# A change to a kernel

A Trainium2 kernel in Tile for eight cores. Each change is traced through the code before it is run; then its result is given, and at the end why.

## The inputs

From the reference program:

~~~python
kernel_name = 'mk_decoder_postln_d1_seqx_r4_31ab53'
~~~

The reference program's inputs, by name, type and shape, before any split over the cores:

~~~text
x: bfloat16 [4, 512, 512]
ctx_2048: bfloat16 [4, 512, 512]
L0_attn_ln_g: bfloat16 [512]
L0_attn_ln_b: bfloat16 [512]
L0_attn_Wq: bfloat16 [512, 512]
L0_attn_bq: bfloat16 [512]
L0_attn_Wk: bfloat16 [512, 512]
L0_attn_bk: bfloat16 [512]
L0_attn_Wv: bfloat16 [512, 512]
L0_attn_bv: bfloat16 [512]
L0_attn_Wo: bfloat16 [512, 512]
L0_attn_bo: bfloat16 [512]
L0_ffn_router_weight: bfloat16 [512, 64]
L0_ffn_gate_proj: bfloat16 [64, 512, 192]
L0_ffn_up_proj: bfloat16 [64, 512, 192]
L0_ffn_down_proj: bfloat16 [64, 192, 512]
~~~

## The kernel

This version passes the check below.

~~~python
import numpy as np
import concourse.bass as bass
import concourse.tile as tile
from concourse import mybir
BF = mybir.dt.bfloat16
F16 = mybir.dt.float16
F32 = mybir.dt.float32
I32 = mybir.dt.int32
U32 = mybir.dt.uint32
ALU = mybir.AluOpType
AF = mybir.ActivationFunctionType
AX = mybir.AxisListType.X
GROUPS = [list(range(8))]
NEG = -1.0e9
SCALE = 1.0 / float(np.sqrt(32.0))
def input_shard_spec():
    b = ("core_a", "core_b")
    e = ("core_a", "core_b", "hbm")
    return {
        "x": (b, None, None),
        "ctx_2048": (b, None, None),
        "L0_ffn_gate_proj": (e, None, None),
        "L0_ffn_up_proj": (e, None, None),
        "L0_ffn_down_proj": (e, None, None),
    }
def _consts():
    p = np.arange(128)
    ident = np.eye(128)
    tri = np.where(p[None, :] <= p[:, None], 0.0, NEG)
    ustrict = (p[:, None] < p[None, :]) * 1.0
    ones = np.ones((128, 128))
    cb = np.concatenate([ident, tri, ustrict, ones], axis=1)
    iotas = np.tile(np.repeat(np.arange(16.0), 8), 16)[None, :].repeat(128, 0)
    rowp1 = np.zeros((128, 16, 8))
    for bb in range(4):
        for blk in range(4):
            a = 0 if blk < 2 else 1
            h = {0: 0, 1: 1, 2: 1, 3: 0}[blk]
            rowp1[:, bb * 4 + blk, :] = (a * 1024 + (2 * bb + h) * 128 + p + 1)[:, None]
    rmat = ((p[:, None] // 8) % 8 == p[None, :] // 16) * 1.0
    emask = np.zeros((128, 8, 2))
    emask[p, p % 8, p // 64] = 1.0
    lomask = (np.arange(16)[None, :] == (p % 16)[:, None]) * 1.0
    ch = np.concatenate([iotas, rowp1.reshape(128, 128), rmat, emask.reshape(128, -1), lomask], axis=1)
    trash = np.tile(2049.0 + p[:, None] + 128.0 * np.arange(2)[None, :], (1, 8))
    return cb.astype(np.float32), ch.astype(np.float32), trash.astype(np.float32)
def kernel(tc, ins, outs):
    nc = tc.nc
    out = outs[0]
    cb_np, ch_np, trash_np = _consts()
    aux = np.zeros((8, 3, 16, 768), np.float32)
    aux[:, 0, :, 256:768] = 1.0
    aux[:, 1, :, 384:512] = 1.0
    aux[:, 2, :, 640:768] = 1.0
    for c in range(8):
        aux[c, 1, :, 0:128] = NEG if c % 2 == 0 else 0.0
        aux[c, 2, :, 128:256] = 0.0 if c % 2 == 0 else NEG
    import ml_dtypes
    cb_d = nc.inline_tensor(cb_np, name="cst_b")
    ch_d = nc.inline_tensor(ch_np, name="cst_h")
    tr_d = nc.inline_tensor(trash_np, name="cst_t")
    ax_d = nc.inline_tensor(aux.astype(ml_dtypes.bfloat16), name="cst_a")
    import contextlib
    with contextlib.ExitStack() as es:
        W = es.enter_context(tc.sbuf_pool(name="w", bufs=1))
        wk = es.enter_context(tc.sbuf_pool(name="wk", bufs=2))
        es_at = contextlib.ExitStack()
        AT = es_at.enter_context(tc.sbuf_pool(name="at", bufs=1))
        ps = es.enter_context(tc.psum_pool(name="ps", bufs=1))
        def pa(name, shape=(128, 512), dt=F32):
            return ps.tile(list(shape), dt, tag="a", bufs=3, name=name)
        def pb(name, shape=(128, 512), dt=F32):
            return ps.tile(list(shape), dt, tag="b", bufs=3, name=name)
        def py(name):
            return ps.tile([128, 512], F32, tag="y", bufs=1, name=name)
        om = ps.tile([128, 512], F32, tag="o", bufs=1, name="om")
        EV = mybir.EngineType
        es_m = contextlib.ExitStack()
        es_m.enter_context(tc.manual_schedule(engines={EV.PE}))
        es_e = contextlib.ExitStack()
        es_e.enter_context(tc.manual_schedule(engines={EV.DVE, EV.Activation, EV.Pool, EV.SP}))
        wu = W.tile([128, 512], BF, name="wu")
        nc.vector.memset(wu[:], 0.0)
        half = W.tile([128, 4], F32, name="half")
        nc.vector.memset(half[:], -0.5)
        pid = nc.sync.partition_id()
        pidg = nc.gpsimd.partition_id()
        h = pid % 2
        blk = [h * 128, (1 - h) * 128, (3 - h) * 128, (2 + h) * 128]
        xk = AT.tile([128, 4, 512], BF, name="xk")
        for i in range(4):
            xd = nc.sync.dma_start(out=xk[:, i, :], in_=ins["x"][0, bass.ds(blk[i], 128), :])
        id32 = W.tile([128, 128], F32, name="id32")
        nc.scalar.dma_start(out=id32[:], in_=cb_d[:, 0:128])
        gb = W.tile([128, 2, 4], BF, name="gb")
        nc.scalar.dma_start(out=gb[:, 0, :], in_=ins["L0_attn_ln_g"][:].rearrange("(p k) -> p k", k=4))
        nc.scalar.dma_start(out=gb[:, 1, :], in_=ins["L0_attn_ln_b"][:].rearrange("(p k) -> p k", k=4))
        def wload(name, eng, pat="(p k) n -> p k n"):
            t = AT.tile([128, 4, 512], BF, tag=name, name=name)
            kw = {"k": 4} if "(p k)" in pat else {"m": 4}
            eng.dma_start(out=t[:], in_=ins[name][:, :].rearrange(pat, **kw))
            return t
        st1 = AT.tile([128, 16, 768], BF, name="st1")
        st2 = AT.tile([128, 16, 768], BF, name="st2")
        st2f = st2[:].rearrange("p h t -> p (h t)").bitcast(F32)
        cb = W.tile([128, 512], BF, name="cb")
        nc.gpsimd.dma_start(out=cb[:], in_=cb_d[:, :])
        ident, tri, ustr, ones = (cb[:, 128 * i:128 * (i + 1)] for i in range(4))
        st1f = st1[:].rearrange("p h t -> p (h t)").bitcast(F32)
        nc.gpsimd.memset(st1f[96:128, 0:2048], 0.0)
        brow = AT.tile([12, 128], BF, name="brow")
        for i, n in enumerate(("bq", "bk", "bv")):
            nc.sync.dma_start(out=brow[4 * i:4 * i + 4, :], in_=ins["L0_attn_" + n][:].rearrange("(m p) -> m p", m=4))
        wv = wload("L0_attn_Wv", nc.sync)
        wo = wload("L0_attn_Wo", nc.sync, "(m p) n -> p m n")
        borow = AT.tile([1, 512], BF, name="borow")
        nc.sync.dma_start(out=borow[:], in_=ins["L0_attn_bo"][:].rearrange("(o n) -> o n", o=1))
        ctx = AT.tile([128, 4, 512], BF, name="ctx")
        for i in range(4):
            nc.sync.dma_start(out=ctx[:, i, :], in_=ins["ctx_2048"][0, bass.ds(blk[i], 128), :])
        gbf = W.tile([128, 2, 4], F32, name="gbf")
        vh = AT.tile([128, 4, 16, 33], BF, name="vh")
        vl = AT.tile([128, 4, 16, 33], BF, name="vl")
        v2 = AT.tile([128, 4, 16, 33], BF, name="v2")
        pg = nc.dram_tensor("pg", [2304, 512], BF)
        xg = nc.dram_tensor("xg", [2048, 512], BF)
        def warm(n):
            for _ in range(n):
                nc.tensor.matmul(om[:, 392:512], wu[:, 0:128], wu[:, 0:120], start=True, stop=True)
        def ln_rs(mv):
            rs = wk.tile([128, 1], F32, tag="rs", bufs=8, name="rs")
            nc.gpsimd.tensor_scalar_add(rs[:], mv[:, 1:2], 1e-5)
            nc.gpsimd.tensor_tensor(rs[:], rs[:], half[:, 0:1], ALU.pow)
            return rs
        def ln_stats(y):
            st = wk.tile([128, 6], F32, tag="st", bufs=4, name="st")
            nc.vector.bn_stats(st[:], y)
            mv = wk.tile([128, 2], F32, tag="mv", bufs=8, name="mv")
            nc.vector.bn_aggr(mv[:], st[:])
            return mv, ln_rs(mv)
        def ln_apply(dst, y, mv, rs):
            nc.vector.tensor_scalar(dst, y, mv[:, 0:1], rs[:, 0:1], ALU.subtract, ALU.mult)
        warm(70)
        xn = AT.tile([128, 4, 512], F32, tag="A", name="xn")
        mv4 = wk.tile([128, 4, 2], F32, bufs=1, name="mv4")
        rs4 = wk.tile([128, 4], F32, bufs=1, name="rs4")
        nb4 = wk.tile([128, 4], F32, bufs=1, name="nb4")
        def stats4(i):
            st = wk.tile([128, 6], F32, tag="st", bufs=4, name="st")
            nc.vector.bn_stats(st[:], xk[:, i, :])
            nc.vector.bn_aggr(mv4[:, i, :], st[:])
        def rs_nb(i, n):
            r = rs4[:, i:i + n]
            nc.gpsimd.tensor_scalar_add(r, mv4[:, i:i + n, 1], 1e-5)
            nc.gpsimd.tensor_tensor(r, r, half[:, 0:n], ALU.pow)
        def nb_xn(i, n):
            nc.vector.scalar_tensor_tensor(nb4[:, i:i + n], mv4[:, i:i + n, 0], -1.0, rs4[:, i:i + n], ALU.mult, ALU.mult)
            for j in range(i, i + n):
                nc.scalar.activation(out=xn[:, j, :], in_=xk[:, j, :], func=AF.Identity, scale=rs4[:, j:j + 1], bias=nb4[:, j:j + 1])
        stats4(0)
        rs_nb(0, 1)
        stats4(1)
        nb_xn(0, 1)
        stats4(2)
        wkk = wload("L0_attn_Wk", nc.scalar)
        rs_nb(1, 2)
        stats4(3)
        rs_nb(3, 1)
        nb_xn(1, 2)
        wq = wload("L0_attn_Wq", nc.scalar)
        nb_xn(3, 1)
        nc.vector.tensor_copy(gbf[:], gb[:])
        bps = pa("bps", [128, 12], BF)
        nc.tensor.transpose(bps[:], brow[:], ident[0:12, 0:12])
        bcol = W.tile([128, 12], F32, name="bcol")
        nc.vector.tensor_copy(bcol[:], bps[:])
        cbp = om[:, 0:12]
        def bias(i, w_):
            for m in range(4):
                for k in range(4):
                    nc.tensor.matmul(cbp[:, 4 * i + m:4 * i + m + 1], w_[:, k, 128 * m:128 * (m + 1)], gb[:, 1, k:k + 1], start=(k == 0), stop=(k == 3))
        bias(2, wv)
        bv2 = W.tile([128, 2, 4], BF, name="bv2")
        nc.vector.tensor_tensor(bcol[:, 8:12], bcol[:, 8:12], cbp[:, 8:12], ALU.add)
        nc.vector.tensor_copy(bv2[:, 0, :], bcol[:, 8:12])
        nc.vector.tensor_tensor(bv2[:, 1, :], bcol[:, 8:12], bv2[:, 0, :], ALU.subtract)
        cps = ps.tile([128, 512], F32, tag="y", bufs=1, name="cps")
        def crow(ms):
            for m in ms:
                for f in range(2):
                    nc.tensor.matmul(cps[:], bv2[:, f, m:m + 1].to_broadcast([128, 128]), wo[:, m, :], start=(m == 0 and f == 0), stop=False)
            if 3 in ms:
                nc.tensor.matmul(cps[:], cb[0:1, 384:512], borow[:], start=False, stop=True)
        xh = AT.tile([128, 4, 512], BF, tag="B", name="xh")
        xl = AT.tile([128, 4, 512], BF, tag="C", name="xl")
        for k in range(4):
            tp = pa("tpx")
            for i in range(4):
                nc.tensor.transpose(tp[:, 128 * i:128 * (i + 1)], xn[:, i, k::4], id32[:])
            if k > 0:
                crow([[0, 1], [2], [3]][k - 1])
            nc.scalar.activation(out=xh[:, k, :], in_=tp[:], func=AF.Identity, scale=gbf[:, 0, k:k + 1])
            nc.vector.scalar_tensor_tensor(xl[:, k, :], tp[:], gbf[:, 0, k:k + 1], xh[:, k, :], ALU.mult, ALU.subtract)
        bias(0, wq)
        bias(1, wkk)
        nc.vector.tensor_tensor(bcol[:, 0:8], bcol[:, 0:8], cbp[:, 0:8], ALU.add)
        wr = W.tile([128, 4, 64], BF, name="wr")
        nc.scalar.dma_start(out=wr[:], in_=ins["L0_ffn_router_weight"][:, :].rearrange("(p k) n -> p k n", k=4))
        nc.gpsimd.memset(st1f[96:128, 2048:6144], 0.0)
        nc.gpsimd.dma_start(out=st1[96:99, :, :], in_=ax_d[bass.ds(pidg, 1), :, :, :].rearrange("o r h q -> (o r) h q"))
        nc.gpsimd.memset(vh[:, :, :, 32:33], 1.0)
        nc.gpsimd.memset(vl[:, :, :, 32:33], 0.0)
        dn = [AT.tile([128, 4, 768], BF, tag=f"D{i}", name=f"dn{i}") for i in range(3)]
        def own(t, k):
            return t[:, k, :].rearrange("p (a o t) -> p a o t", a=2, o=2)[:, :, 0, :]
        st1v = st1[:].rearrange("p (m r) t -> p m r t", r=4)
        for mp in range(2):
            ms = slice(2 * mp, 2 * mp + 2)
            for m in (2 * mp, 2 * mp + 1):
                kp, qp = pa("kp"), pb("qp")
                cols = slice(128 * m, 128 * (m + 1))
                for k in range(4):
                    nc.tensor.matmul(kp[:], wkk[:, k, cols], xh[:, k, :], start=(k == 0), stop=False)
                    nc.tensor.matmul(kp[:], wkk[:, k, cols], xl[:, k, :], start=False, stop=(k == 3))
                for k in range(4):
                    qo = qp[:, 0:256].rearrange("p (a t) -> p a t", a=2)
                    nc.tensor.matmul(qo, wq[:, k, cols], own(xh, k), start=(k == 0), stop=False)
                    nc.tensor.matmul(qo, wq[:, k, cols], own(xl, k), start=False, stop=(k == 3))
                nc.scalar.activation(out=dn[0][:, m, 256:768], in_=kp[:], func=AF.Identity, bias=bcol[:, 4 + m:5 + m])
                nc.vector.scalar_tensor_tensor(dn[1][:, m, 256:768], kp[:], bcol[:, 4 + m:5 + m], dn[0][:, m, 256:768], ALU.add, ALU.subtract)
                nc.gpsimd.tensor_copy(dn[2][:, m, 256:768], dn[0][:, m, 256:768])
                nc.scalar.activation(out=dn[0][:, m, 0:256], in_=qp[:, 0:256], func=AF.Identity, bias=bcol[:, m:m + 1])
                nc.vector.scalar_tensor_tensor(dn[2][:, m, 0:256], qp[:, 0:256], bcol[:, m:m + 1], dn[0][:, m, 0:256], ALU.add, ALU.subtract)
                nc.gpsimd.tensor_copy(dn[1][:, m, 0:256], dn[0][:, m, 0:256])
            for b3 in range(3):
                for r in range(4):
                    eng = (nc.sync, nc.gpsimd, nc.sync)[b3]
                    eng.dma_start(out=st1v[32 * b3:32 * b3 + 32, ms, r, :], in_=dn[b3][32 * r:32 * r + 32, ms, :])
        nc.gpsimd.memset(st2f[64:128, :], 0.0)
        nc.gpsimd.dma_start(out=st2[64:67, :, :], in_=ax_d[bass.ds(pidg, 1), :, :, :].rearrange("o r h q -> (o r) h q"))
        cT = AT.tile([128, 4, 512], BF, tag="D1", name="cT")
        st2v = st2[:].rearrange("p (m r) t -> p m r t", r=4)
        cdone = []
        def ctxt(m):
            tp = pb("tpc", [128, 512], BF)
            for i in range(4):
                nc.tensor.transpose(tp[:, 128 * i:128 * (i + 1)], ctx[:, i, 128 * m:128 * (m + 1)], ident)
            nc.scalar.copy(cT[:, m, :], tp[:])
            cdone.append(m)
            if len(cdone) == 4:
                for r in range(4):
                    for row in (0, 32):
                        nc.gpsimd.dma_start(out=st2v[row:row + 32, :, r, 256:768], in_=cT[32 * r:32 * r + 32, :, :])
        vps = {}
        def vproj(i, half_):
            if half_ == 0:
                vps[i] = pb("vp")
            vp = vps[i]
            for k in (0, 1) if half_ == 0 else (2, 3):
                nc.tensor.matmul(vp[:], xh[:, k, 128 * i:128 * (i + 1)], wv[:, k, :], start=(k == 0), stop=False)
                nc.tensor.matmul(vp[:], xl[:, k, 128 * i:128 * (i + 1)], wv[:, k, :], start=False, stop=(k == 3))
            if half_ == 1:
                vp3 = vp[:].rearrange("p (h d) -> p h d", h=16)
                nc.scalar.copy(vh[:, i, :, 0:32], vp3)
                nc.vector.tensor_tensor(vl[:, i, :, 0:32], vp3, vh[:, i, :, 0:32], ALU.subtract)
        nc.gpsimd.memset(v2[:, :, :, 32:33], 1.0)
        for i in range(4):
            nc.gpsimd.tensor_copy(v2[:, i, :, 0:32], ctx[:, i, :].rearrange("p (h d) -> p h d", h=16))
        gw = W.tile([128, 8, 4, 192], BF, name="gw")
        uw = W.tile([128, 8, 4, 192], BF, name="uw")
        d0 = W.tile([128, 8, 512], BF, name="d0")
        d1 = W.tile([128, 8, 512], BF, name="d1")
        gu1 = W.tile([128, 8, 4, 128], BF, name="gu1")
        ch = W.tile([128, 2336], F16, name="ch")
        trash = W.tile([128, 16], F32, name="trash")
        nc.gpsimd.dma_start(out=ch[:], in_=ch_d[:, :])
        nc.gpsimd.dma_start(out=trash[:], in_=tr_d[:, :])
        def g_load(q):
            e2 = slice(2 * q, 2 * q + 2)
            nc.sync.dma_start(out=gw[:, e2], in_=ins["L0_ffn_gate_proj"][e2, :, :].rearrange("e (p k) n -> p e k n", k=4))
            nc.gpsimd.tensor_copy(gu1[:, e2, :, 0:64], gw[:, e2, :, 128:192])
        def u_load(q):
            e2 = slice(2 * q, 2 * q + 2)
            nc.sync.dma_start(out=uw[:, e2], in_=ins["L0_ffn_up_proj"][e2, :, :].rearrange("e (p k) n -> p e k n", k=4))
            nc.gpsimd.tensor_copy(gu1[:, e2, :, 64:128], uw[:, e2, :, 128:192])
        def d_load(q):
            e4 = slice(4 * q, 4 * q + 4)
            nc.sync.dma_start(out=d0[:, e4], in_=ins["L0_ffn_down_proj"][e4, 0:128, :].rearrange("e p n -> p e n"))
            nc.sync.dma_start(out=d1[0:64, e4], in_=ins["L0_ffn_down_proj"][e4, 128:192, :].rearrange("e p n -> p e n"))
        def z_load(a, n):
            nc.sync.dma_start(out=pg[128 * a:128 * (a + n), :].rearrange("(a p) d -> p a d", p=128), in_=wu[:].unsqueeze(1).to_broadcast([128, n, 512]))
        nc.gpsimd.memset(d1[64:128, :, :], 0.0)
        paced = []
        for q in range(4):
            paced += [lambda q=q: g_load(q), lambda q=q: u_load(q)]
        paced += [lambda: d_load(0), lambda: d_load(1), lambda: z_load(0, 4), lambda: (z_load(4, 4), z_load(8, 10))]
        es_e.close()
        iotas = ch[:, 0:2048].rearrange("p (c s e) -> p c s e", c=16, s=16)
        rowp1, rmat = ch[:, 2048:2176], ch[:, 2176:2304]
        emask = ch[:, 2304:2320].rearrange("p (e b) -> p e b", e=8)
        lomask = ch[:, 2320:2336]
        class Attention:
            def __init__(self, sx, r0, vs, post):
                self.sx, self.r0, self.vs, self.post = sx, r0, vs, post
                self.nm, self.P = {}, {}
            def q(self, hd, a):
                return self.sx[:, hd, 128 * a:128 * a + 128]
            def k(self, hd, lo, hi):
                return self.sx[:, hd, 256 + lo:256 + hi]
            def p1(self, a, u):
                g, c = u // 4, u % 4
                if (a, g) not in self.nm:
                    self.nm[a, g] = wk.tile([128, 8 if a == 0 else 4], BF, tag=f"nm{a}", bufs=3, name="nm")
                xa = pa("s1")
                if a == 0:
                    for j in range(2):
                        hd = 2 * u + j
                        nc.tensor.matmul(xa[:, 256 * j:256 * j + 256], self.q(hd, 0), self.k(hd, 0, 256), start=True, stop=True)
                        nc.tensor.matmul(xa[:, 256 * j:256 * j + 128], ident, tri, start=False, stop=True, skip_group_check=True)
                    nc.vector.reduce_max(self.nm[a, g][:, 2 * c:2 * c + 2], xa[:].rearrange("p (j k) -> p j k", j=2), axis=AX, negate=True)
                else:
                    nc.tensor.matmul(xa[:], self.q(u, 1), self.k(u, 0, 512), start=True, stop=True)
                    nc.tensor.matmul(xa[:, 256:384], ident, tri, start=False, stop=True, skip_group_check=True)
                    nc.vector.reduce_max(self.nm[a, g][:, c:c + 1], xa[:], axis=AX, negate=True)
            def row(self, a, g):
                n = 8 if a == 0 else 4
                mt = om[0:n, 264:392]
                nc.tensor.matmul(mt, self.nm[a, g][:], ident, start=True, stop=True)
                mts = wk.tile([8, 128], BF, tag="mts", bufs=3, name="mts")
                nc.scalar.copy(mts[0:n, :], mt)
                rd = nc.sync.dma_start(out=self.sx[self.r0:self.r0 + 1, n * g:n * g + n, 128 * a:128 * a + 128], in_=mts[0:n, :])
                with tc.issue_after(rd.ins):
                    paced.pop(0)()
            def s2(self, a, u):
                tt = pb("s2")
                nk = 2 if a == 0 else 4
                for j in range(4 // nk):
                    hd = 4 // nk * u + j
                    for kb in range(nk):
                        c0 = 128 * (nk * j + kb)
                        nc.tensor.matmul(tt[:, c0:c0 + 128], self.k(hd, 128 * kb, 128 * kb + 128), self.q(hd, a), start=True, stop=True)
                        if kb == 2 * a:
                            nc.tensor.matmul(tt[:, c0:c0 + 128], tri, ident, start=False, stop=True, skip_group_check=True)
                t = AT.tile([128, 512], F16, tag="pT", bufs=10, name="pT")
                nc.scalar.activation(out=t[:], in_=tt[:], func=AF.Exp, scale=SCALE)
                self.P[a, u] = t
            def av(self, a, g):
                n, nk = (8, 2) if a == 0 else (4, 4)
                o0 = 0 if a == 0 else 132 * (g % 2)
                o = om[:, o0:o0 + 33 * n].rearrange("p (i d) -> p i d", i=n)
                for i in range(n):
                    src = self.P[a, 4 * g + 4 * i // n]
                    i2 = i % (n // 4)
                    c, tot = 0, nk * len(self.vs)
                    for kb in range(nk):
                        c0 = 128 * (nk * i2 + kb)
                        for v_ in self.vs:
                            nc.tensor.matmul(o[:, i, :], src[:, c0:c0 + 128], v_[:, kb, n * g + i, :], start=(c == 0), stop=(c == tot - 1))
                            c += 1
                rc = wk.tile([128, 8, 1], F32, tag="rc", bufs=2, name="rc")
                nc.vector.reciprocal(rc[:, 0:n], o[:, :, 32:33])
                aof = wk.tile([128, 256], F32, tag="aof", bufs=2, name="aof")
                nc.vector.tensor_tensor(aof[:, 0:32 * n].rearrange("p (i d) -> p i d", i=n), o[:, :, 0:32], rc[:, 0:n].to_broadcast([128, n, 32]), ALU.mult)
                self.post(a, g, aof[:, 0:32 * n])
        aoT = AT.tile([128, 4, 2, 2, 128], BF, tag="B", name="aoT")
        hls = {}
        def post1(a, g, aof):
            w_ = 256 if a == 0 else 128
            hl = wk.tile([128, 2, 256], BF, tag="hl", bufs=4, name="hl")
            nc.scalar.copy(hl[:, 0, 0:w_], aof)
            nc.vector.tensor_tensor(hl[:, 1, 0:w_], aof, hl[:, 0, 0:w_], ALU.subtract)
            for m in range(w_ // 128):
                hls[a, w_ // 128 * g + m] = hl[:, :, 128 * m:128 * m + 128]
        xr = AT.tile([128, 2, 512], F32, tag="L0_attn_Wk", name="xr")
        xrp = AT.tile([128, 2, 2, 512], BF, tag="L0_attn_Wq", name="xrp")
        def resid():
            for a in range(2):
                nc.vector.tensor_tensor(xr[:, a, :], cps[:], xk[:, 2 * a, :], ALU.add)
                nc.gpsimd.tensor_copy(xrp[:, a, 0, :], xr[:, a, :])
                nc.gpsimd.tensor_tensor(xrp[:, a, 1, :], xr[:, a, :], xrp[:, a, 0, :], ALU.subtract)
        yps = {}
        def aot(a, ms):
            tp = pb("tpo", [128, 4, 2, 128], BF)
            for i, m in enumerate(ms):
                for f in range(2):
                    nc.tensor.transpose(tp[:, i, f, :], hls[a, m][:, f, :], ident)
            nc.scalar.copy(aoT[:, ms[0]:ms[-1] + 1, a], tp[:, 0:len(ms)])
        def wom(a, ms):
            if 0 in ms:
                yps[a] = py("yp")
                for f in range(2):
                    nc.tensor.matmul(yps[a][:], ident, xrp[:, a, f, :], start=(f == 0), stop=False)
            for m in ms:
                for f in range(2):
                    nc.tensor.matmul(yps[a][:], aoT[:, m, a, f, :], wo[:, m, :], start=False, stop=(m == 3 and f == 1))
        x1 = AT.tile([128, 2, 512], F32, tag="A", name="x1")
        x1hls = AT.tile([128, 2, 16, 64], BF, tag="D0", name="x1hls")
        def ln1(a):
            yp = yps[a]
            mv, rs = ln_stats(yp[:])
            nb = wk.tile([128, 1], F32, tag="nb", bufs=4, name="nb")
            nc.vector.scalar_tensor_tensor(nb[:], mv[:, 0:1], -1.0, rs[:], ALU.mult, ALU.mult)
            v = lambda t: t.rearrange("p (h d) -> p h d", h=16)
            nc.scalar.activation(out=x1hls[:, a, :, 0:32], in_=v(yp[:]), func=AF.Identity, scale=rs[:, 0:1], bias=nb[:, 0:1])
            nc.scalar.activation(out=x1[:, a, :], in_=yp[:], func=AF.Identity, scale=rs[:, 0:1], bias=nb[:, 0:1])
            nc.vector.tensor_tensor(x1hls[:, a, :, 32:64], v(x1[:, a, :]), x1hls[:, a, :, 0:32], ALU.subtract)
        def x1t(a):
            for g in range(2):
                tq = pb("tpq", [64, 8, 128], BF)
                for i in range(8):
                    nc.tensor.transpose(tq[:, i, :], x1hls[:, a, 8 * g + i, :], ident)
                nc.scalar.copy(st2[0:64, 8 * g:8 * g + 8, 128 * a:128 * a + 128], tq[:])
        y2 = AT.tile([128, 2, 512], F32, tag="L0_attn_Wv", name="y2")
        ysts = wk.tile([128, 2, 4, 6], F32, bufs=1, name="ysts")
        def post2(a, g, aof):
            w_ = 256 if a == 0 else 128
            cols = slice(w_ * g, w_ * g + w_)
            (nc.vector if a == 1 and g == 3 else nc.gpsimd).tensor_tensor(y2[:, a, cols], aof, x1[:, a, cols], ALU.add)
            nc.vector.bn_stats(ysts[:, a, g, :], y2[:, a, cols])
        x2f = W.tile([128, 2, 512], F32, name="x2f")
        x2 = W.tile([128, 2, 512], BF, name="x2")
        x2T = AT.tile([128, 4, 256], F32, tag="C", name="x2T")
        wr32 = W.tile([128, 4, 64], F32, name="wr32")
        nc.gpsimd.tensor_copy(wr32[:], wr[:])
        wt = W.tile([128, 8, 2, 8], BF, name="wt")
        m8 = W.tile([128, 2, 8], F32, name="m8")
        nm = W.tile([128, 2], F32, name="nmr")
        sm = W.tile([128, 2], F32, name="sm")
        ex = W.tile([128, 2, 64], F32, name="ex")
        em = W.tile([128, 2, 64], F32, name="em")
        def ln2(a):
            mv = wk.tile([128, 2], F32, tag="mv", bufs=8, name="mv")
            nc.vector.bn_aggr(mv[:], ysts[:, a, 0:2 + 2 * a, :].rearrange("p m s -> p (m s)"))
            rs = ln_rs(mv)
            ln_apply(x2f[:, a, :], y2[:, a, :], mv, rs)
        def x2t(a):
            tq = pb("tpr", [128, 4, 128])
            for k in range(4):
                nc.tensor.transpose(tq[:, k, :], x2f[:, a, k::4], id32[:])
            nc.scalar.copy(x2T[:, :, 128 * a:128 * (a + 1)], tq[:])
            nc.gpsimd.tensor_copy(x2[:, a, :], x2f[:, a, :])
        def router(a):
            lp = pb("lp", [128, 64])
            for k in range(4):
                nc.tensor.matmul(lp[:], x2T[:, k, 128 * a:128 * (a + 1)], wr32[:, k, :], start=(k == 0), stop=(k == 3))
            nc.vector.max(m8[:, a, :], lp[:])
            nc.vector.tensor_scalar_mul(nm[:, a:a + 1], m8[:, a, 0:1], -1.0)
            nc.scalar.activation(out=ex[:, a, :], in_=lp[:], func=AF.Exp, bias=nm[:, a:a + 1])
            nc.vector.tensor_scalar_max(ex[:, a, :], ex[:, a, :], 1e-30)
            nc.vector.scalar_tensor_tensor(em[:, a, :], lp[:], m8[:, a, 7:8], ex[:, a, :], ALU.is_ge, ALU.mult, accum_out=sm[:, a:a + 1])
            nc.vector.reciprocal(sm[:, a:a + 1], sm[:, a:a + 1])
            nc.vector.tensor_scalar_mul(wt[:, :, a, :], em[:, a, :].rearrange("p (s e) -> p s e", s=8), sm[:, a:a + 1])
        s_, c_ = Attention(st1, 96, (vh, vl), post1), Attention(st2, 64, (v2,), post2)
        plan = """
            s.V10 s.V00 s.V20 s.Q1 s.Q0 s.Q3 s.V21 s.Q2 s.P7 s.V01 s.RS s.Q7 s.Q4 s.Q6 s.R00 s.V30 s.Q5 s.V31 s.V11 s.S02 s.R01
            s.S00 s.P5 s.P2 s.P1 s.S03 s.P3 s.S01 s.P9 s.C0 s.P0 s.A00 s.S06 s.S04 s.R10 s.S05 s.S07 s.P8 s.P11 s.P10 s.C1 s.P12
            s.A01 s.R12 s.S10 s.T00 s.S13 s.P14 s.S12 s.P15 s.S11 s.P13 s.P4 s.S111 s.T01 s.P6 s.R13 s.S19 s.A10 s.R11 s.S18 s.S110
            s.C2 s.W0 s.S15 s.N0 s.S14 s.S17 s.A12 s.S115 s.S16 s.S114 s.S113 w5 s.A11 s.C3 s.S112 s.X0 s.T10 s.A13 s.W10 s.T11
            s.W11 s.N1 c.Q0 c.Q5 c.Q6 c.Q4 c.Q7 c.Q3 c.Q2 c.R01 c.Q1 s.X1 w4 c.R00 c.S07 c.P7 c.P0 c.P2 c.S05 c.P14 c.S04 c.P1 c.S01
            c.P3 c.P5 c.S00 c.S06 c.P8 c.R10 c.P4 c.S02 c.S03 c.P6 c.P9 c.P10 c.A00 c.R11 c.P11 c.S11 c.S10 c.S13 c.P15 c.R12 c.S12
            c.P13 c.P12 c.S15 c.S14 c.S16 c.A01 c.R13 c.S17 c.S111 c.S19 c.A10 c.S110 c.S18 c.L0 c.A11 c.S115 c.S112 c.S113 c.A12
            c.S114 c.M0 c.A13 c.O0 c.L1 w24 w3
        """
        for op in plan.split():
            if op[0] == "w":
                warm(int(op[1:]))
                continue
            at = s_ if op[0] == "s" else c_
            k_, v_ = op[2], op[3:]
            if v_ == "S":
                resid()
            elif k_ == "P":
                at.p1(1, int(v_))
            elif k_ == "Q":
                at.p1(0, int(v_))
            elif k_ in "RSAV":
                {"R": at.row, "S": at.s2, "A": at.av, "V": vproj}[k_](int(v_[0]), int(v_[1:]))
            elif k_ == "T":
                aot(int(v_[0]), {"00": [0, 1], "01": [2, 3], "10": [0, 1, 2], "11": [3]}[v_])
            elif k_ == "W":
                wom(int(v_[0]), {"0": [0, 1, 2, 3], "10": [0, 1, 2], "11": [3]}[v_])
            else:
                {"C": ctxt, "N": ln1, "X": x1t, "L": ln2, "M": x2t, "O": router}[k_](int(v_))
        warm(10)
        x2t(1)
        warm(4)
        router(1)
        warm(28)
        sj = wk.tile([128, 1], F32, name="sj")
        nc.scalar.activation(out=sj[:], in_=sm[:, 1:2], func=AF.Silu)
        wall = W.tile([128, 8, 2, 8], BF, name="wall")
        with tc.collective(replica_groups=GROUPS, shared_outs=[wall[:], xg[:, :]], sems=3) as cc:
            i1 = cc.remote_dma_broadcast_einops(wall[:].rearrange("p r a e -> p r (a e)"), wt[:].rearrange("p s a e -> p (s a e)"),
                                                remote_sem=cc.sems[0], rearrange="R p (S f) -> S p R f")
            incs = []
            for a in range(2):
                incs.append(cc.remote_dma_broadcast_einops(xg[1024 * a:1024 * (a + 1), :], x2[:, a, :], remote_sem=cc.sems[1 + a],
                                                           repeat="R p d -> S (R p) d"))
            cc.wait_inc(cc.sems[0], i1, acquire=[wall[:]])
            for a in range(2):
                cc.wait_inc(cc.sems[1 + a], incs[a], acquire=[xg[1024 * a:1024 * (a + 1), :]])
        es_at.close()
        MO = es.enter_context(tc.sbuf_pool(name="mo", bufs=1, reuse_waits="tile"))
        hbuf = [MO.tile([128, 512], BF, name=f"hbuf{i}") for i in range(3)]
        for i in range(3):
            nc.gpsimd.memset(hbuf[i][64:128, 256:512], 0.0)
        x2l = MO.tile([128, 2, 512], BF, name="x2l")
        for a in range(2):
            nc.gpsimd.tensor_tensor(x2l[:, a, :], x2f[:, a, :], x2[:, a, :], ALU.subtract)
        wl = W.tile([128, 16, 8], F16, name="wl")
        mk = W.tile([128, 16, 8], BF, name="mk")
        wv4 = wall[:].rearrange("p (b h) a e -> p b h a e", h=2)
        for bk, (hh, a) in enumerate(((0, 0), (1, 0), (1, 1), (0, 1))):
            nc.vector.tensor_single_scalar(mk[:].rearrange("p (b k) e -> p b k e", k=4)[:, :, bk, :], wv4[:, :, hh, a, :], 0.0, ALU.is_gt)
        pp = pa("pos")
        nc.tensor.matmul(pp[:, 0:128], ustr, mk[:].rearrange("p c e -> p (c e)"), start=True, stop=False)
        for c in range(15):
            nc.tensor.matmul(pp[:, 8 * (c + 1):128].rearrange("p (c e) -> p c e", e=8), ones,
                             mk[:, c:c + 1, :].to_broadcast([128, 15 - c, 8]), start=False, stop=(c == 14))
        for bk, (hh, a) in enumerate(((0, 0), (1, 0), (1, 1), (0, 1))):
            nc.vector.tensor_copy(wl[:].rearrange("p (b k) e -> p b k e", k=4)[:, :, bk, :], wv4[:, :, hh, a, :])
        off = W.tile([128, 128], F32, name="off")
        nc.vector.tensor_scalar(off[:], mk[:].rearrange("p c e -> p (c e)"), -4096.0, 4096.0, ALU.mult, ALU.add)
        pi = W.tile([128, 128], I32, name="pi")
        nc.vector.tensor_tensor(pi[:], pp[:, 0:128], off[:], ALU.add)
        hi_i = W.tile([128, 2, 128], I32, name="hi_i")
        nc.vector.tensor_single_scalar(hi_i[:, 0, :], pi[:], 4, ALU.arith_shift_right)
        nc.vector.tensor_single_scalar(hi_i[:, 1, :], pi[:], 15, ALU.bitwise_and)
        hl16 = W.tile([128, 2, 128], F16, name="hl16")
        nc.vector.tensor_copy(hl16[:], hi_i[:])
        H = MO.tile([128, 16, 128], F16, name="H")
        L = MO.tile([128, 16, 128], F16, name="L")
        RW = MO.tile([128, 2, 16, 128], F16, name="RW")
        warm(28)
        hv = [v.rearrange("p (c o e) -> p c o e", c=16, o=1) for v in (hl16[:, 0, :], hl16[:, 1, :], rowp1, wl[:].rearrange("p c e -> p (c e)"))]
        bc = lambda i, q: hv[i][:, 8 * q:8 * q + 8].to_broadcast([128, 8, 16, 8])
        se = lambda v, q: v[:, 8 * q:8 * q + 8].rearrange("p c (s e) -> p c s e", s=16)
        for q in range(2):
            nc.vector.tensor_tensor(se(L, q), bc(1, q), iotas[:, 0:8], ALU.is_equal)
            nc.vector.tensor_tensor(se(H, q), bc(0, q), iotas[:, 0:8], ALU.is_equal)
            nc.vector.tensor_tensor(se(RW[:, 0], q), se(L, q), bc(2, q), ALU.mult)
        def dmat(f):
            D = pa("D", [128, 128])
            for c in range(16):
                nc.tensor.matmul(D[:], H[:, c, :], RW[:, f, c, :], start=(c == 0), stop=(c == 15))
                if c == 7 and f == 0:
                    warm(6)
            return D
        E2 = MO.tile([128, 2, 8, 2, 16], F16, name="E2")
        E3 = MO.tile([128, 2, 16, 16], F32, name="E3")
        S = W.tile([128, 2, 16], F32, name="S")
        gidx = W.tile([128, 16], U32, name="gidx")
        tz = W.tile([128, 16], F32, name="tz")
        sidx = W.tile([128, 16], U32, name="sidx")
        S2 = pa("S2")
        def slots(f):
            D = dmat(f)
            nc.vector.tensor_tensor(E2[:, f], D[:].rearrange("p (s e o) -> p e o s", e=8, o=1).to_broadcast([128, 8, 2, 16]),
                                    emask.unsqueeze(3).to_broadcast([128, 8, 2, 16]), ALU.mult)
            if f == 0:
                warm(8)
            nc.tensor.matmul(S2[:, 256 * f:256 * f + 256], rmat, E2[:, f].rearrange("p e b s -> p (e b s)"), start=True, stop=True)
            nc.vector.tensor_tensor(E3[:, f], S2[:, 256 * f:256 * f + 256].rearrange("p (x s) -> p x s", s=16), lomask.unsqueeze(1).to_broadcast([128, 16, 16]), ALU.mult)
            nc.vector.reduce_sum(S[:, f, :], E3[:, f], axis=AX)
        slots(0)
        nc.vector.tensor_scalar(gidx[:], S[:, 0, :], -1.0, 0.0, ALU.add, ALU.max)
        for q in range(2):
            nc.vector.tensor_tensor(se(RW[:, 1], q), se(L, q), bc(3, q), ALU.mult)
        nc.vector.scalar_tensor_tensor(tz[:], S[:, 0, :], 0.0, trash[:], ALU.is_equal, ALU.mult)
        nc.vector.scalar_tensor_tensor(sidx[:], S[:, 0, :], -1.0, tz[:], ALU.add, ALU.add)
        warm(20)
        slots(1)
        warm(16)
        es_x = contextlib.ExitStack()
        es_x.enter_context(tc.manual_schedule(engines={EV.Pool}))
        xs, xeTs, gps, hs_, scat = {}, {}, {}, {}, {}
        def gather(e):
            for b in range(2):
                xs[e, b] = MO.tile([128, 512], BF, tag="xs", bufs=16, name="xs")
                nc.gpsimd.indirect_dma_start(out=xs[e, b][:], out_offset=None, in_=xg[:, :],
                                             in_offset=bass.IndirectOffsetOnAxis(ap=gidx[:, 2 * e + b:2 * e + b + 1], axis=0))
        def xpose(e):
            tp = pa("tpe", [128, 4, 256], BF)
            for b in range(2):
                for k in range(4):
                    nc.tensor.transpose(tp[:, k, 128 * b:128 * (b + 1)], xs[e, b][:, k::4], ident)
            xeTs[e] = MO.tile([128, 4, 256], BF, tag="xeT", bufs=3, name="xeT")
            nc.vector.tensor_copy(xeTs[e][:], tp[:])
        def gateup(e):
            gp, gq = pb("gp"), pb("gq", [128, 256])
            for w_, dst in ((gw[:, e, :, 0:128], gp[:, 0:256]), (uw[:, e, :, 0:128], gp[:, 256:512]), (gu1[:, e], gq[:])):
                for k in range(4):
                    nc.tensor.matmul(dst, w_[:, k, :], xeTs[e][:, k, :], start=(k == 0), stop=(k == 3))
            s0 = MO.tile([128, 512], BF, tag="s0", bufs=2, name="s0")
            hh = hbuf[e % 3]
            nc.scalar.activation(out=s0[:, 0:256], in_=gp[:, 0:256], func=AF.Silu)
            nc.vector.tensor_tensor(hh[:, 0:256], s0[:, 0:256], gp[:, 256:512], ALU.mult)
            nc.scalar.activation(out=s0[0:64, 256:512], in_=gq[0:64, :], func=AF.Silu)
            nc.vector.tensor_tensor(hh[0:64, 256:512], s0[0:64, 256:512], gq[64:128, :], ALU.mult)
            hs_[e] = hh
        def down(e):
            for b in range(2):
                yp = pa("yp2")
                nc.tensor.matmul(yp[:], hs_[e][:, 128 * b:128 * b + 128], d0[:, e, :], start=True, stop=False)
                nc.tensor.matmul(yp[:], hs_[e][:, 256 + 128 * b:256 + 128 * b + 128], d1[:, e, :], start=False, stop=True)
                ys = MO.tile([128, 512], BF, tag="ys", bufs=12, name="ys")
                nc.scalar.activation(out=ys[:], in_=yp[:], func=AF.Copy, scale=S[:, 1, 2 * e + b:2 * e + b + 1])
                scat[e, b] = ys
        def scatter(e):
            first = None
            for b in range(2):
                c = 2 * e + b
                di = nc.gpsimd.indirect_dma_start(out=pg[:, :], out_offset=bass.IndirectOffsetOnAxis(ap=sidx[:, c:c + 1], axis=0),
                                                  in_=scat[e, b][:], in_offset=None, compute_op=ALU.add)
                if b == 1:
                    tc.declare_no_dep(di.ins, first.ins, reason="the two halves of an expert hold different tokens")
                first = di
        for e in range(5):
            gather(e)
        xpose(0)
        gateup(0)
        xpose(1)
        down(0)
        scatter(0)
        gather(5)
        xpose(2)
        gateup(1)
        for e in range(2, 8):
            if e < 7:
                xpose(e + 1)
            if e == 2:
                down(1)
            gateup(e)
            if e > 2:
                down(e - 1)
            scatter(e - 1)
            if e + 4 < 8:
                gather(e + 4)
        down(7)
        scatter(7)
        part = MO.tile([128, 2, 8, 512], BF, name="part")
        with tc.collective(replica_groups=GROUPS, shared_outs=[part[:]], sems=2) as cc:
            incs = []
            for a in range(2):
                incs.append(cc.remote_dma_broadcast_einops(part[:, a], pg[1024 * a:1024 * (a + 1), :], remote_sem=cc.sems[a],
                                                           rearrange="R (S p) d -> S p R d"))
            for a in range(2):
                cc.wait_inc(cc.sems[a], incs[a], acquire=[part[:, a]])
        es_x.close()
        warm(60)
        yfs = [pa("yf") for a in range(2)]
        for a in range(2):
            nc.tensor.matmul(yfs[a][:], ident, x2[:, a, :], start=True, stop=False)
            nc.tensor.matmul(yfs[a][:], ident, x2l[:, a, :], start=False, stop=False)
        warm(160)
        xo = MO.tile([128, 2, 512], BF, name="xo")
        for a in range(2):
            for r in range(8):
                nc.tensor.matmul(yfs[a][:], ident, part[:, a, r, :], start=False, stop=(r == 7))
            mv, rs = ln_stats(yfs[a][:])
            ln_apply(xo[:, a, :], yfs[a][:], mv, rs)
            if a == 0:
                warm(4)
        es_m.close()
        fin = MO.tile([128, 2, 8, 512], BF, name="fin")
        with tc.collective(replica_groups=GROUPS, shared_outs=[fin[:]], sems=2) as cc:
            incs = []
            for a in range(2):
                incs.append(cc.remote_dma_broadcast_einops(fin[:, a], xo[:, a, :], remote_sem=cc.sems[a], repeat="R p d -> S p R d"))
            for a in range(2):
                cc.wait_inc(cc.sems[a], incs[a], acquire=[fin[:, a]])
        for a in range(2):
            fv = fin[:, a].rearrange("p (b h) d -> p b h d", h=2)
            for hh in range(2):
                bk = (hh if a == 0 else 3 - hh) * 128
                eng = nc.sync if hh == 0 else nc.scalar
                eng.dma_start(out=out[:, bk:bk + 128, :].rearrange("b t d -> t b d"), in_=fv[:, :, hh, :])
~~~

## The check

Each version is built for the chip and then run in the instruction-level simulator with its race detector on. The run must end, and the outputs must be finite and agree with the reference within bounds. A version can fail by a data race, a semaphore race, a deadlock, NaN or inf, wrong values, a read of memory that it has not written, or a refusal by the build. The simulator fills memory that was never written with NaN and refuses most reads of bytes that still belong to an earlier tile. Tile gives a tile its slot at its first write; tiles of one tag take their slots in the order in which the code first writes them, while other ready work may be reordered; a deadlock over slots is found when the kernel is built.

## Change 1, to the kernel above

~~~diff
--- before.py
+++ after.py
@@ -452,14 +452,14 @@
             nc.vector.tensor_scalar_mul(wt[:, :, a, :], em[:, a, :].rearrange("p (s e) -> p s e", s=8), sm[:, a:a + 1])
         s_, c_ = Attention(st1, 96, (vh, vl), post1), Attention(st2, 64, (v2,), post2)
         plan = """
-            s.V10 s.V00 s.V20 s.Q1 s.Q0 s.Q3 s.V21 s.Q2 s.P7 s.V01 s.RS s.Q7 s.Q4 s.Q6 s.R00 s.V30 s.Q5 s.V31 s.V11 s.S02 s.R01
-            s.S00 s.P5 s.P2 s.P1 s.S03 s.P3 s.S01 s.P9 s.C0 s.P0 s.A00 s.S06 s.S04 s.R10 s.S05 s.S07 s.P8 s.P11 s.P10 s.C1 s.P12
-            s.A01 s.R12 s.S10 s.T00 s.S13 s.P14 s.S12 s.P15 s.S11 s.P13 s.P4 s.S111 s.T01 s.P6 s.R13 s.S19 s.A10 s.R11 s.S18 s.S110
-            s.C2 s.W0 s.S15 s.N0 s.S14 s.S17 s.A12 s.S115 s.S16 s.S114 s.S113 w5 s.A11 s.C3 s.S112 s.X0 s.T10 s.A13 s.W10 s.T11
-            s.W11 s.N1 c.Q0 c.Q5 c.Q6 c.Q4 c.Q7 c.Q3 c.Q2 c.R01 c.Q1 s.X1 w4 c.R00 c.S07 c.P7 c.P0 c.P2 c.S05 c.P14 c.S04 c.P1 c.S01
-            c.P3 c.P5 c.S00 c.S06 c.P8 c.R10 c.P4 c.S02 c.S03 c.P6 c.P9 c.P10 c.A00 c.R11 c.P11 c.S11 c.S10 c.S13 c.P15 c.R12 c.S12
-            c.P13 c.P12 c.S15 c.S14 c.S16 c.A01 c.R13 c.S17 c.S111 c.S19 c.A10 c.S110 c.S18 c.L0 c.A11 c.S115 c.S112 c.S113 c.A12
-            c.S114 c.M0 c.A13 c.O0 c.L1 w24 w3
+            s.RS s.V10 s.V30 s.P0 s.P1 s.P4 s.V31 s.V11 s.P6 s.P3 s.P7 s.V20 s.P2 s.V00 s.Q4 s.P11 s.R10 s.P10 s.V01 s.P5 s.V21 s.Q1
+            s.R11 s.S10 s.Q2 s.S12 s.P8 s.Q3 s.S11 s.Q0 s.S13 s.S16 s.Q5 s.Q7 s.R00 s.Q6 s.S17 s.P15 s.P9 s.S15 s.R01 s.P13 s.S14
+            s.P14 s.S02 s.R12 s.S00 s.P12 s.S01 s.S03 s.R13 s.S06 s.S07 s.S05 s.S04 s.A00 s.S111 s.S110 s.S18 s.A01 s.S19 s.C0 s.T00
+            s.A11 s.T01 s.S115 s.S112 s.A12 s.W0 s.S113 s.N0 s.S114 s.A10 s.C1 s.A13 s.C2 s.T10 s.C3 w7 s.X0 s.W10 s.T11 s.W11 s.N1
+            w15 c.Q1 c.Q3 c.Q7 c.Q5 c.Q2 c.Q0 s.X1 c.Q4 c.Q6 c.R00 c.P0 c.P11 c.R01 c.P9 c.P2 c.P3 c.S00 c.S03 c.P6 c.P4 c.S02 c.P1
+            c.S07 c.P8 c.S04 c.P7 c.R10 c.P10 c.S06 c.P5 c.S01 c.P13 c.S05 c.R12 c.P12 c.R11 c.S13 c.P15 c.S11 c.S12 c.A01 c.S10
+            c.P14 c.S110 c.S19 c.S16 c.R13 c.S15 c.A00 c.S17 c.S18 c.A10 c.S14 c.S111 c.L0 c.S115 c.A11 c.S114 c.S112 c.S113 c.A12
+            c.M0 c.A13 c.O0 c.L1 w24 w3
         """
         for op in plan.split():
             if op[0] == "w":
~~~

### Trace

1. The diff has one hunk: the `plan` string is replaced, and every op's order changes.
   - `s.RS` moves to the front (`cps`, `xr`, `xrp`).
   - `V` ops are reordered (PSUM tag `b`, `vh`, `vl`).
   - `P` and `Q` move (tag `a`, `nm0`, `nm1`).
   - `R` moves (`om[.., 264:392]`, `mts`, row `r0` of `st1`/`st2`, `paced`).
   - `S` moves (tag `b`, tag `pT`), and `A` moves (`om[.., 0:264]`, `rc`, `aof`).
   - `T`, `W`, `N`, `C`, `X` and the `c.` ops are reordered, and the warm counts change.
   - No shape, dtype or engine of any instruction changes.

2. Which order is fixed? `es_m.enter_context(tc.manual_schedule(engines={EV.PE}))` is closed only near the end, so TensorE runs in plan order. `es_e.close()` comes before the plan, so the other engines are scheduled freely. The Trainium skill's TensorE page says matmuls start and complete in program order, with only weight loads pulled ahead. A TensorE instruction that cannot get its operand or slot therefore holds up all later matmuls.

3. `s.RS` first: does it overwrite live weights? `xr` uses tag `L0_attn_Wk` and `xrp` uses `L0_attn_Wq`. Each is 4096 bytes per partition in a one-slot tag, the same size as the weight tile. All reads of `wkk` and `wq` (`bias` and the `kp`/`qp` loops) stand before the plan on TensorE, so the release can come. `cps` gets its `stop=True` in `crow([3])`, also before. This place closes.

4. `V` ops on tag `b`, three slots. `V10` and `V30` open two; `V31` and `V11` finish them. `V20` and `V00` open two more, then `V01` and `V21` finish. Between them stand only `P`, `Q` and `R`, which take tag `a` or `om`. At most three `b` tiles are needed, and the halves run 0 then 1 for every i. Every `V` precedes the first `A`, so `vh` and `vl` are written. Closed.

5. `nm1`, three slots: is a fourth group opened too early? `P0 P1 P3 P2` fill group 0, `P4 P6 P7` start group 1, and `P11` opens group 2: three live. Then `R10` frees group 0. `P10 P5`, then `R11`, free group 1. `P15` opens group 3 with only group 2 live. `R12` follows 11, 10, 8, 9; `R13` follows 15, 13, 14, 12. `nm0` in `s.` has two tiles: `R00` follows Q1, Q2, Q3, Q0 and `R01` follows Q4, Q5, Q7, Q6. No row reads an unwritten column. Closed.

6. `S` after its `R`? `S10 S12 S11 S13` follow `R10`. `S16 S17 S15 S14` follow `R11`. `S02 S00 S01 S03` follow `R00`, and `S06 S07 S05 S04` follow `R01`. The max row is in place each time, so the values are not at risk here.

7. `pT` slots: `t = AT.tile([128, 512], F16, tag="pT", bufs=10, name="pT")`, first written by the `Exp` of each `S`. Only `av` reads them, as `src = self.P[a, 4 * g + 4 * i // n]`, four tiles per `A`. The new order counted by hand, with no `A` op in between:
   - `S10` 1, `S12` 2, `S11` 3, `S13` 4
   - `S16` 5, `S17` 6, `S15` 7, `S14` 8
   - `S02` 9, `S00` 10
   - `S01` 11, `S03` 12, `S06` 13, `S07` 14, `S05` 15, `S04` 16
   - then `A00`, the first `A` of the plan.

   Sixteen tiles are asked of ten slots before the first release.

8. Could the eleventh simply wait while TensorE goes on to an `A`? The `Exp` of `S01` has no slot, so its `tt` tile in tag `b` stays held. `S03` takes a second `b` slot and its `Exp` also waits. `R13` uses `om` and passes. `S06` takes the third `b` slot. `S07` needs a fourth of three, and no `b` tile can be released until an `Exp` runs. TensorE stops at `S07`, before `A00`.

9. Could another reader free a `pT` slot? `self.P` is read only in `av`, and `A10` and `A11` come after `A00` in the fixed order. Even if `A00` were reached, it reads `P[0,1]` and `P[0,3]`, written by the `Exp` of `S01` and `S03`, the eleventh and twelfth. The free scheduling of ScalarE does not help: tiles of one tag are first written in code order, and any choice of ten among sixteen still leaves six waiting against three `b` slots. The cycle closes: `Exp` of `S01` waits for an `A`, the `A` waits behind `S07`, and `S07` waits for the `Exp`.

10. Does the old order contradict the count of ten? There `S02 S00 S03 S01` is followed by `A00`, and `S06 S04 S05 S07` by `A01`. Then `S10 S13 S12 S11 S111 S19` reach six before `A10`. Two remain; `S18 S110 S15 S14 S17` bring seven before `A12`. Three remain; `S115 S16 S114 S113` bring seven before `A11`. Then `S112` precedes `A13`. The old `s.` part never passes seven, so ten slots suffice there.

11. The `c.` half, briefly. `S00 S03 S02 S07 S04 S06 S01 S05` make eight, and `S13 S11 S12` eleven, but `A01` follows directly with its four tiles already among the eight. One held `b` tile does not stop TensorE, so it drains. `S10 S110 S19 S16 S15` then reach twelve before `A00`, with two `b` tiles held, and it drains too. All four `C` ops and `X0` precede the `c.Q` ops, and `X1` precedes `c.P0`. Twelve `R` ops match the twelve entries of `paced`. No earlier fault is found there.

12. Forecast: the slot cycle among `pT`, tag `b` and the fixed TensorE order is certain on every schedule and is found when the kernel is built. No other place shows a fault that could be met before it. The expected outcome is a deadlock.

Verdict before the run: it deadlocks (chance of passing: 2 in 100).

### Result

The version deadlocked.

~~~text
concourse.bass_interp.DeadlockException: Deadlock detected!
Tile pT_807 (needed by I-808, InstActivation from kernel.py::345) is waiting for a slot of tag 'pT' (without tag= or offset=, a tile's tag is its name) of pool 'at' (bufs=10); all of that tag's slots are held by pT_645, pT_659, pT_677, pT_691, pT_699, pT_731, pT_748, pT_766, pT_779, pT_794.
Tile s2_833 (needed by I-834, InstMatmult from kernel.py::341) is waiting for a slot of tag 'b' of pool 'ps' (bufs=3); all of that tag's slots are held by s2_800, s2_809, s2_824.
If the tiles on a line above must be live at the same time, raise bufs= for their tag or give some of them another tag.
Core 0, ins I-817, InstActivation from kernel.py::345 deadlocked waiting for instruction I-808, InstActivation from kernel.py::345 to start in instruction I-817
Core 0, ins I-832, InstActivation from kernel.py::345 deadlocked waiting for instruction I-817, InstActivation from kernel.py::345 to start in instruction I-832
Core 0, ins I-835, InstMatmult from kernel.py::343 deadlocked waiting for instruction I-834, InstMatmult from kernel.py::341 to start in instruction I-835
Core 0, ins I-836, InstMatmult from kernel.py::341 deadlocked waiting for instruction I-835, InstMatmult from kernel.py::343 to start in instruction I-836
Core 0, ins I-837, InstMatmult from kernel.py::341 deadlocked waiting for instruction I-836, InstMatmult from kernel.py::341 to start in instruction I-837
Core 0, ins I-837, InstMatmult from kernel.py::341 deadlocked waiting for instruction I-835, InstMatmult from kernel.py::343 to start in instruction I-837
Core 0, ins I-838, InstMatmult from kernel.py::343 deadlocked waiting for instruction I-836, InstMatmult from kernel.py::341 to start in instruction I-838
Core 0, ins I-838, InstMatmult from kernel.py::343 deadlocked waiting for instruction I-835, InstMatmult from kernel.py::343 to start in instruction I-838
[cut]
~~~

## Trying a fix

Steps 7 to 9 found it: `pT_807` with I-808 is the eleventh `Exp`, of `s.S01`; `s2_800`, `s2_809`, `s2_824` block I-834 at `s.S07`. A repair must release four `pT` slots before `s.S01`; `s.A10` can, its inputs being complete. The message is cut.

~~~diff
--- before.py
+++ after.py
@@ -455,6 +455,6 @@
             s.RS s.V10 s.V30 s.P0 s.P1 s.P4 s.V31 s.V11 s.P6 s.P3 s.P7 s.V20 s.P2 s.V00 s.Q4 s.P11 s.R10 s.P10 s.V01 s.P5 s.V21 s.Q1
             s.R11 s.S10 s.Q2 s.S12 s.P8 s.Q3 s.S11 s.Q0 s.S13 s.S16 s.Q5 s.Q7 s.R00 s.Q6 s.S17 s.P15 s.P9 s.S15 s.R01 s.P13 s.S14
-            s.P14 s.S02 s.R12 s.S00 s.P12 s.S01 s.S03 s.R13 s.S06 s.S07 s.S05 s.S04 s.A00 s.S111 s.S110 s.S18 s.A01 s.S19 s.C0 s.T00
-            s.A11 s.T01 s.S115 s.S112 s.A12 s.W0 s.S113 s.N0 s.S114 s.A10 s.C1 s.A13 s.C2 s.T10 s.C3 w7 s.X0 s.W10 s.T11 s.W11 s.N1
+            s.P14 s.S02 s.R12 s.S00 s.P12 s.A10 s.S01 s.S03 s.R13 s.S06 s.S07 s.S05 s.S04 s.A00 s.S111 s.S110 s.S18 s.A01 s.S19 s.C0 s.T00
+            s.A11 s.T01 s.S115 s.S112 s.A12 s.W0 s.S113 s.N0 s.S114 s.C1 s.A13 s.C2 s.T10 s.C3 w7 s.X0 s.W10 s.T11 s.W11 s.N1
             w15 c.Q1 c.Q3 c.Q7 c.Q5 c.Q2 c.Q0 s.X1 c.Q4 c.Q6 c.R00 c.P0 c.P11 c.R01 c.P9 c.P2 c.P3 c.S00 c.S03 c.P6 c.P4 c.S02 c.P1
             c.S07 c.P8 c.S04 c.P7 c.R10 c.P10 c.S06 c.P5 c.S01 c.P13 c.S05 c.R12 c.P12 c.R11 c.S13 c.P15 c.S11 c.S12 c.A01 c.S10
~~~

`s.A10` leaves six `pT` tiles. Six more requests precede `s.A00`; only the last two wait, holding two of three `b` slots, and `s.A00` needs neither. Then eleven are requested before `s.A01`, one waiting. The four `hl` slots also suffice: `T00` and `T01` release two before `s.A12`. Space and the `c.` order stay unchanged. A fault hidden elsewhere in the reordered plan is the remaining risk, and it looks small. Chance of passing: 88 in 100.

The patched version passed the check.

The pass confirms that an earlier `s.A10` breaks the slot cycle; the patched version was not run on a chip. The patch cures the fault, adding no wait or tile. It gives up one placement of the new plan. "must release four `pT` slots before `s.S01`" is too strict: `s.A10` before `s.S07` would free them in time, as it takes no tag `b` tile. A larger `bufs` would have to be at least 13, since with 12 slots four `Exp` ops before `s.A00` would wait against three `b` slots; whether the three KiB more per partition fit was not tried. No other place needs mending.

## Why change 1 failed

The code gives the deciding rule: under `manual_schedule(engines={EV.PE})`, an op that releases `pT` tiles must come before the first op that asks for another tag `b` tile while scores waiting for a `pT` slot hold all three, and it must read only tiles that got slots. Before the change, each `A` op of the `s.` half came once its four `Exp` tiles were written, with at most seven `pT` tiles live, so no `Exp` there waited for a slot.

On a chip. The build stops while the instructions are being ordered, so no program exists and nothing reaches a chip.

The trace in hindsight. The forecast before the run was right, and steps 7 to 9 decided it. Step 1 says too much with "every op's order changes": the tail `c.M0 c.A13 c.O0 c.L1 w24 w3` is the same in both plans, which does not touch the verdict. The recount bears out the peak of seven in step 10 and the eleven and twelve tiles in step 11. The first build stopped inside the `s.` half, so it did not test the drain that step 11 argues for the `c.` half. The patched version leaves the `c.` order as it was and passes, which supports that argument. The trace did not count the `nm` tiles of the `c.` half; by recount their three slots for `nm1` suffice: groups 0, 2 and 1 are open before `c.R10`, and group 3 opens only after it.

To carry over. When a fixed TensorE order is reshuffled, count for each tag the tiles first written before the op that releases one. Where the count passes `bufs`, check whether the PSUM tiles held back stop the queue before that op, and whether it reads only tiles that got slots.
